# A change to a kernel

A Trainium2 kernel in raw Bass. Each change is traced through the code before it is run; then its result is given, and at the end why.

## The inputs

From the reference program:

~~~python
kernel_name = 'mk_flamingo_gated_d2_seqx_r4_046ee8'
~~~

The reference program's inputs, by name, type and shape:

~~~text
x: float32 [8, 256, 512]
ctx_2048: float32 [8, 256, 512]
g_xattn: float32 [2]
g_ffn: float32 [2]
L0_xattn_wq: float32 [512, 2048]
L0_xattn_wk: float32 [512, 512]
L0_xattn_wv: float32 [512, 512]
L0_xattn_wo: float32 [2048, 512]
L0_xattn_wk_ctx: float32 [512, 512]
L0_xattn_wv_ctx: float32 [512, 512]
L0_xattn_q_norm_w: float32 [128]
L0_xattn_k_norm_w: float32 [128]
L0_ffn_w_gate: float32 [512, 2048]
L0_ffn_w_up: float32 [512, 2048]
L0_ffn_w_down: float32 [2048, 512]
L1_ffn_w1: float32 [2048, 512]
L1_ffn_b1: float32 [2048]
L1_ffn_w2: float32 [512, 2048]
L1_ffn_b2: float32 [512]
~~~

## The kernel

This version passes the check below. Parts that the changes do not touch are left out, as marked.

~~~python
from contextlib import ExitStack
import numpy as np
import concourse.bass as bass
from concourse import mybir
F32 = mybir.dt.float32
F32R = mybir.dt.float32r
BF16 = mybir.dt.bfloat16
I32 = mybir.dt.int32
ALU = mybir.AluOpType
ACT = mybir.ActivationFunctionType
AX_X = mybir.AxisListType.X
P = 128
B, L, D = 8, 256, 512
PAIRS = B // 2
TOK = 2 * L
TT = TOK // P
DC = D // P
HQ, HKV, HD = 16, 4, 128
GROUP = HQ // HKV
INNER = 2048
IC = INNER // P
H1, HD1 = 16, 32
# ... lines 23 to 26 left out
class Counter:
    def __init__(self, sem, per):
        self.sem = sem
        self.per = per
    def start(self, eng):
        eng.sem_inc(self.sem, self.per)
    def at(self, turn, n):
        assert -self.per < n <= self.per
        return self.sem, turn * self.per + (self.per + n)
def wait_apart(eng, steps, turn, n, passed):
    eng.wait_ge(*steps.at(turn, n))
    eng.sem_inc(passed, 1)
# ... lines 39 to 45 left out
    for k, (wh, wl, xh, xl) in enumerate(terms):
        pe.matmul(out, wh, xh, start=(start and k == 0), stop=False)
        pe.matmul(out, wl, xh, start=False, stop=False)
        last = pe.matmul(out, wh, xl, start=False, stop=(stop and k == len(terms) - 1))
    return last
class Alloc:
    def __init__(self, ctx, nc, tag):
        self.ctx, self.nc, self.tag, self.sems = ctx, nc, tag, []
    def sb(self, name, shape, dt=F32):
        return self.ctx.enter_context(self.nc.sbuf_tensor(self.tag + name, shape, dt))
    def bank(self, name, shape=(P, 512), dt=F32):
        return self.ctx.enter_context(self.nc.psum_tensor(self.tag + name, list(shape), dt))
# ... lines 58 to 60 left out
    def counter(self, name, per):
        return Counter(self.sem(name), per)
# ... lines 63 to 65 left out
class WeightSplit:
    def __init__(self, mem, pieces, raw=2):
        self.pieces = pieces
        self.raw = [mem.sb(f"w_raw{i}", [P, 4, 512]) for i in range(raw)] if isinstance(raw, int) else raw
        self.n = len(self.raw)
        self.arrived = [mem.sem(f"w_arrived{i}") for i in range(self.n)]
        self.hi_ready = mem.sem("w_hi_ready")
        self.ready = mem.sem("w_ready")
# ... lines 74 to 80 left out
    def split_hi(self, act, n):
        src, view, hi, lo = self.pieces[n]
        act.wait_ge(self.arrived[n % self.n], 16 * (n // self.n + 1))
        act.activation(hi, view(self.raw[n % self.n]), ACT.Copy).then_inc(self.hi_ready, 1)
    def split_lo(self, dve, n):
        src, view, hi, lo = self.pieces[n]
        dve.wait_ge(self.hi_ready, n + 1)
        dve.tensor_tensor(lo, view(self.raw[n % self.n]), hi.bitcast(F32), ALU.subtract).then_inc(self.ready, 1)
def whole(raw):
    return raw[:]
# ... lines 91 to 145 stand in the diff
    return last
def keys_values(nc, io, c, scr):
    with ExitStack() as ctx:
        mem = Alloc(ctx, nc, "kv_")
        SRC = 2
        w_hi = [mem.sb(f"w_hi{i}", [P, DC, 512], F32R) for i in range(4)]
        w_lo = [mem.sb(f"w_lo{i}", [P, DC, 512], F32R) for i in range(4)]
        wk, wv = [2, 0], [3, 1]
        names = ["L0_xattn_wk_ctx", "L0_xattn_wv_ctx", "L0_xattn_wk", "L0_xattn_wv"]
        weights = WeightSplit(mem, [(io[n].rearrange("(k p) n -> p k n", p=P), whole, w_hi[i][:], w_lo[i][:])
                                    for i, n in enumerate(names)])
        x = mem.sb("x", [P, TT, D])
        cx = mem.sb("cx", [P, TT, D])
# ... lines 159 to 168 left out
        kt = [mem.sb(f"kt{s}", [P, HKV, TOK]) for s in range(SRC)]
# ... lines 170 to 174 left out
        T = [mem.bank(f"T{i}") for i in range(2)]
        K = [mem.bank(f"K{i}") for i in range(2)]
        V = [mem.bank(f"V{i}") for i in range(2)]
        KT = [mem.bank(f"KT{i}") for i in range(2)]
        NB = SRC * DC
        NT = SRC * TT
        x_arrived = mem.counter("x_arrived", 16)
        cx_arrived = mem.counter("cx_arrived", 16)
        T_full = mem.counter("T_full", NB)
        hi_done = mem.counter("hi_done", NB)
        lo_done = mem.counter("lo_done", NB)
# ... lines 186 to 201 left out
        passed = mem.sem("passed")
# ... lines 203 to 205 left out
        ln = LayerNorm(mem, x_arrived, x)
# ... lines 207 to 211 left out
        def _(sp):
            for s in (x_arrived, cx_arrived, xt_stored, *kv_stored):
                s.start(sp)
            def load_cx(turn):
                sp.dma_start(cx[:], io["ctx_2048"][turn]).then_inc(cx_arrived.sem, 16)
            def load_x(turn):
                sp.dma_start(x[:], io["x"][turn]).then_inc(x_arrived.sem, 16)
            sp.dma_start(c.ident[:], io["c_ident"]).then_inc(first_setup, 16)
# ... lines 220 to 223 left out
            sp.dma_start(c.gates[:, 0:2], io["g_xattn"].partition_broadcast(P)).then_inc(setup, 16)
            sp.dma_start(c.gates[:, 2:4], io["g_ffn"].partition_broadcast(P)).then_inc(setup, 16)
# ... lines 226 to 230 left out
            def body(turn, more):
                if more:
                    sp.wait_ge(*T_full.at(turn, DC))
                    load_cx(turn + 1)
                    sp.wait_ge(*ln.xn_ready.at(turn, TT))
# ... lines 236 to 267 left out
        def _(pe):
# ... lines 269 to 271 left out
            def turn_bank(turn, n):
                if n == 0:
                    pe.wait_ge(*cx_arrived.at(turn, 16))
                if n == DC:
                    pe.wait_ge(*ln.xn_ready.at(turn, TT))
                pe.wait_ge(*lo_done.at(turn, n - 1))
                bank_transposes(pe, T[n % 2], cx if n < DC else ln.xn, n % DC, c.ident).then_inc(T_full.sem, 1)
# ... lines 279 to 313 left out
        def _(act):
            for s in (hi_done, sq_done, kt_done, v_hi_done):
                s.start(act)
            def split_hi(turn, n):
                s, k = source(n)
                act.wait_ge(*T_full.at(turn, n + 1))
                if k == 0:
                    act.wait_ge(*V_full.at(turn, n + TT - NT))
                    if s == 0:
                        act.wait_ge(*xt_stored.at(turn, 0))
                act.activation(t_hi[s][:, k, :], T[n % 2][:], ACT.Copy).then_inc(hi_done.sem, 1)
# ... lines 325 to 359 left out
            def split_lo(turn, n):
                s, k = source(n)
                dve.wait_ge(*hi_done.at(turn, n + 1))
                dve.tensor_tensor(t_lo[s][:, k, :], T[n % 2][:], t_hi[s][:, k, :].bitcast(F32),
                                  ALU.subtract).then_inc(lo_done.sem, 1)
# ... lines 365 to 424 left out
def attention(nc, io, c, scr):
    with ExitStack() as ctx:
        mem = Alloc(ctx, nc, "at_")
# ... lines 428 to 440 left out
        qt = [mem.sb(f"qt{i}", [P, GROUP, TOK]) for i in range(2)]
        qv = mem.sb("qv", [P, GROUP * TT])
        rq = [mem.sb(f"rq{i}", [P, GROUP * TT]) for i in range(2)]
        UNITS = HKV * 2 * 2
        S_N = UNITS * GROUP
        nmax = mem.sb("nmax", [P, S_N])
        bias = mem.sb("bias", [P, S_N])
        sums = mem.sb("sums", [P, S_N])
        rsum = mem.sb("rsum", [P, S_N])
        prob = [mem.sb(f"prob{i}", [P, GROUP, 2 * L]) for i in range(2)]
# ... lines 451 to 454 left out
        ot = [mem.sb(f"ot{i}", [P, GROUP, L]) for i in range(2)]
# ... lines 456 to 460 left out
        S = [mem.bank(f"S{i}") for i in range(2)]
        PT = [mem.bank(f"PT{i}") for i in range(2)]
        O = mem.bank("O")
        Q = mem.bank("Q")
        R = mem.bank("R")
# ... lines 466 to 468 left out
        T_N = sum(blocks)
# ... lines 470 to 483 left out
        S_full = mem.counter("S_full", S_N)
        max_done = mem.counter("max_done", S_N)
        bias_done = mem.counter("bias_done", S_N)
        exp_done = mem.counter("exp_done", S_N)
        rsum_done = mem.counter("rsum_done", S_N // 2)
        normed = mem.counter("normed", S_N)
        PT_full = mem.counter("PT_full", T_N)
        pt_hi_done = mem.counter("pt_hi_done", T_N)
        pt_done = mem.counter("pt_done", T_N)
        PV_done = mem.counter("PV_done", T_N)
        o_done = mem.counter("o_done", UNITS)
        o_stored = [mem.counter(f"o_stored{i}", HKV * 32) for i in range(2)]
        setup = mem.sem("setup")
        passed = mem.sem("passed")
# ... lines 498 to 612 left out
            def turn_probs(turn, u, kb):
                e = first[u] + kb
                pe.wait_ge(*pt_done.at(turn, e - 1))
                for h in range(GROUP):
                    if kb == 0:
                        pe.wait_ge(*normed.at(turn, GROUP * u + h + 1))
                    last = pe.transpose(PT[e % 2][:, h * P:(h + 1) * P], prob[u % 2][:, h, kb * P:(kb + 1) * P],
                                        c.ident[:])
                last.then_inc(PT_full.sem, 1)
            def values(turn, u, kb):
                g, b, qb = units[u]
                e = first[u] + kb
                pe.wait_ge(*pt_done.at(turn, e + 1))
                if kb == 0:
                    pe.wait_ge(*o_done.at(turn, u))
                s, at = 1 if kb < 2 else 0, (slice(None), 2 * b + kb % 2, slice(g * HD, (g + 1) * HD))
                three_passes(pe, O[:], [(v_hi[s][at], v_lo[s][at], pt_hi[e % 4][:], pt_lo[e % 4][:])],
                             start=(kb == 0), stop=(kb == blocks[u] - 1)).then_inc(PV_done.sem, 1)
# ... lines 631 to 682 left out
            def keep_probs(turn, u, kb):
                e = first[u] + kb
                act.wait_ge(*PT_full.at(turn, e + 1))
                act.wait_ge(*PV_done.at(turn, e - 3))
                act.activation(pt_hi[e % 4][:], PT[e % 2][:], ACT.Copy).then_inc(pt_hi_done.sem, 1)
# ... lines 688 to 791 left out
def down(nc, io, c, scr, tag, w, gate, x_from, x_to):
    with ExitStack() as ctx:
        mem = Alloc(ctx, nc, tag)
# ... lines 795 to 806 left out
        x_arrived = [mem.counter(f"x_arrived{t}", 16) for t in range(TT)]
        hi_done = mem.counter("hi_done", TT)
        lo_done = mem.counter("lo_done", TT)
        Y_full = mem.counter("Y_full", TT)
        y_done = mem.counter("y_done", TT)
        y_stored = [mem.counter(f"y_stored{t}", 16) for t in range(TT)]
# ... lines 813 to 865 left out
            def split_hi(turn, t):
                act.wait_ge(*a_arrived[t].at(turn, 16))
                act.wait_ge(*Y_full.at(turn, t - 1))
                act.activation(a_hi[t % 2][:], a[t][:], ACT.Copy).then_inc(hi_done.sem, 1)
# ... lines 870 to 880 left out
        def _(dve):
            lo_done.start(dve)
            y_done.start(dve)
            def split_lo(turn, t):
                dve.wait_ge(*hi_done.at(turn, t + 1))
                dve.tensor_tensor(a_lo[t % 2][:], a[t][:], a_hi[t % 2][:].bitcast(F32),
                                  ALU.subtract).then_inc(lo_done.sem, 1)
            def add(turn, t):
# ... lines 889 to 912 left out
def gate_up(nc, io, c, scr):
    with ExitStack() as ctx:
        mem = Alloc(ctx, nc, "gu_")
# ... lines 916 to 930 left out
        T = [mem.bank(f"T{i}") for i in range(DC)]
# ... lines 932 to 936 left out
        x_arrived = mem.counter("x_arrived", 16)
        T_full = mem.counter("T_full", DC)
        hi_done = mem.counter("hi_done", DC)
        lo_done = mem.counter("lo_done", DC)
# ... lines 941 to 948 left out
        ln = LayerNorm(mem, x_arrived, x)
# ... lines 950 to 1002 left out
        def _(act):
            for s in (hi_done, silu_done, size_done):
                s.start(act)
            def split_n(turn):
                act.wait_ge(*U_full.at(turn, 0))
                for n in range(DC):
                    act.wait_ge(*T_full.at(turn, n + 1))
                    act.activation(n_hi[:, n, :], T[n][:], ACT.Copy).then_inc(hi_done.sem, 1)
# ... lines 1011 to 1032 left out
        def _(dve):
            for s in (lo_done, h_done, sparse, ln.stats, ln.xn_ready):
                s.start(dve)
            def split_n(turn):
                for n in range(DC):
                    dve.wait_ge(*hi_done.at(turn, n + 1))
                    dve.tensor_tensor(n_lo[:, n, :], T[n][:], n_hi[:, n, :].bitcast(F32),
                                      ALU.subtract).then_inc(lo_done.sem, 1)
            def product(turn, i):
# ... lines 1042 to 1046 left out
                dve.tensor_tensor(h[q % 2][:, j, :], silu[i % 2][:], U[i % 2][:], ALU.mult).then_inc(h_done.sem, 1)
            def choose(turn, q, step):
# ... lines 1049 to 1052 left out
                def after(n):
# ... lines 1054 to 1069 left out
                if step == 2:
                    after(10)
                    dve.scalar_tensor_tensor(out=hq[:, 0, :], in0=score[:, 0, :], scalar=1.5, in1=hq[:, 0, :],
                                             op0=ALU.is_ge, op1=ALU.mult)
                    done(dve.tensor_tensor(hq[:, 1:3, :], score[:, 1:3, :], hq[:, 1:3, :], ALU.mult))
                    done(dve.scalar_tensor_tensor(out=hq[:, 3, :], in0=score[:, 3, :], scalar=1.5, in1=hq[:, 3, :],
                                                  op0=ALU.is_le, op1=ALU.mult))
            def body(turn, more):
                for i in range(IC):
                    q, j = divmod(i, 4)
                    product(turn, i)
                    if more and i == 4:
                        ln.statistics(dve, turn + 1)
                    if more and i == 8:
                        ln.normalise(dve, turn + 1, T_full.at(turn + 1, 0))
# ... lines 1085 to 1087 left out
                    split_n(turn + 1)
                for step in range(3):
                    choose(turn, NC - 1, step)
            ln.vector(dve, 0, T_full.at(0, 0))
            weights.split_lo(dve, 0)
            weights.split_lo(dve, 1)
            split_n(0)
            for n in range(2, WP):
                weights.split_lo(dve, n)
            turns(dve, body)
# ... lines 1098 to 1112 stand in the diff
        ot = [mem.sb(f"ot{i}", [P, D]) for i in range(2)]
        o = [mem.sb(f"o{i}", [P, D]) for i in range(2)]
        y = mem.sb("y", [P, TT, D])
        after = mem.sb("after", [P, P], I32)
# ... lines 1117 to 1134 stand in the diff
        exp_done = mem.counter("exp_done", NU)
        PT_full = mem.counter("PT_full", NU)
        pt_done = mem.counter("pt_done", NU)
        PV_done = mem.counter("PV_done", NU)
        ot_done = mem.counter("ot_done", TT)
        O_turned = mem.counter("O_turned", TT)
# ... lines 1141 to 1305 stand in the diff
                s.start(dve)
            dve.memset(masked[:], MASKED_L1).then_inc(masks, 1)
            for i in (0, 2):
                dve.memset(S[i][:], MASKED_L1).then_inc(masks, 1)
# ... lines 1310 to 1369 stand in the diff
        w1t = mem.sb("w1t", [P, DC, INNER], BF16)
        w2t = mem.sb("w2t", [P, IC, D], BF16)
        raw = mem.sb("raw", [P, 4, 2048])
        sign = [mem.sb(f"sign{i}", [P, 2048], BF16) for i in range(2)]
        wsum = mem.sb("wsum", [P, 8])
        wsum2 = mem.sb("wsum2", [P, 2])
        wmean = mem.sb("wmean", [P, 2])
        b1 = mem.sb("b1", [P, INNER])
        b2 = mem.sb("b2", [P, D])
        b2g = mem.sb("b2g", [P, D])
        magic = mem.sb("magic", [P, 1])
        gain2 = mem.sb("gain2", [P, 1])
        x = mem.sb("x", [P, TT, D])
        junk = [mem.sb(f"junk{i}", [P, n]) for i, n in enumerate((D, INNER))]
        ss = [mem.sb(f"ss{i}", [P, TT]) for i in range(2)]
        am = [mem.sb(f"am{i}", [P, TT]) for i in range(2)]
        ve = [mem.sb(f"ve{i}", [P, TT]) for i in range(2)]
# ... lines 1387 to 1391 left out
        xs = mem.sb("xs", [P, TT, D])
        xb = mem.sb("xb", [P, TT, D])
# ... lines 1394 to 1401 left out
        HT = [mem.bank(f"HT{i}", (P, 1024), BF16) for i in range(2)]
# ... lines 1403 to 1409 left out
        passed = mem.sem("passed")
        magic_set = mem.sem("magic_set")
        W_sum = mem.sem("W_sum")
        x_arrived = [mem.counter(f"x_arrived{t}", 16) for t in range(TT)]
# ... lines 1414 to 1432 left out
        y_done = mem.counter("y_done", TT)
        y_stored = [mem.counter(f"y_stored{t}", 16) for t in range(TT)]
# ... lines 1435 to 1441 left out
        def _(sp):
# ... lines 1443 to 1453 left out
            def load_x(turn, t):
                sp.wait_ge(*xb_done.at(turn, t + 1 - TT))
                sp.dma_start(x[:, t, :], scr.x[2][turn, :, t, :]).then_inc(x_arrived[t].sem, 16)
            def store_y(turn, t):
                wait_apart(sp, y_done, turn, t + 1, passed)
                sp.dma_start(out[turn, :, t, :], y[:, t, :]).then_inc(y_stored[t].sem, 16)
            def step(back):
                for a in back(0):
                    load_x(*a)
                for a in back(4):
                    store_y(*a)
# ... lines 1465 to 1468 left out
        def _(pool):
# ... lines 1470 to 1475 left out
            def step(back):
                for a in back(0):
                    power(0, x_rinv, x_stat, *a)
                for a in back(1):
                    power(1, h_rinv, h_stat, *a)
            tile_steps(pool, step)
        @block.tensor
        def _(pe):
            for s in (XT_full, H_full, HT_full, Y_full):
                s.start(pe)
            for g in range(16):
                n, part = divmod(g, 2)
# ... lines 1488 to 1526 left out
            def step(back):
                for a in back(0):
                    turn_x(*a)
                for a in back(2):
                    turn_h(*a)
                for a in back(0):
                    first_product(*a)
                for a in back(2):
                    second_product(*a)
            tile_steps(pe, step)
        @block.scalar
        def _(act):
            for s in (x_sq, xt_done, gelu_done, h_sq, h_scaled, ht_done):
                s.start(act)
            def keep_signs(g):
                n, part = divmod(g, 2)
                act.wait_ge(WT_full, g + 1)
                for i in range(2):
                    j = 2 * part + i
                    src = HT[g % 2][:, i * 512:(i + 1) * 512].rearrange("p (k o) -> p k o", k=4)
                    if n < 4:
                        dst = w1t[:, :, (4 * n + j) * P:(4 * n + j + 1) * P]
                    else:
                        dst = w2t[:, 4 * j:4 * j + 4, (n - 4) * P:(n - 3) * P]
# ... lines 1551 to 1672 left out
            def finish(turn, t):
                dve.wait_ge(*Y_full.at(turn, t + 1))
                dve.wait_ge(*y_stored[t].at(turn, 0))
                dve.scalar_tensor_tensor(out=y[:, t, :], in0=Y[:], scalar=from_q[1][:, t:t + 1], in1=xb[:, t, :],
                                         op0=ALU.mult, op1=ALU.add).then_inc(y_done.sem, 1)
# ... lines 1678 to 1694 left out
    def __init__(self, ctx, nc):
        mem = Alloc(ctx, nc, "c_")
        self.ident = mem.sb("ident", [P, P])
        self.ident_bf = mem.sb("ident_bf", [P, P], BF16)
        self.gates = mem.sb("gates", [P, 4])
        self.minus_half = mem.sb("minus_half", [P, 16])
        self.ones = mem.sb("ones", [P, P])
class Scratch:
    def __init__(self, nc, kind="Internal"):
# ... lines 1704 to 1721 left out
    after = np.arange(L)[None, :] > np.arange(L)[:, None]
# ... lines 1723 to 1731 left out
def build(nc, io, out, stages=(1, 2, 3, 4, 5, 6, 7), kind="Internal"):
    io = dict(io)
    for n in ("x", "ctx_2048"):
        io[n] = io[n].rearrange("(q a) (b p) d -> q p (a b) d", a=2, p=P)
# ... lines 1736 to 1738 left out
        scr = Scratch(nc, kind)
# ... lines 1740 to 1760 left out
    arrays, io = {}, {}
    for name in _INS:
        arrays[f"in_{name}_dram"] = a = _np.ascontiguousarray(inputs[name])
        io[name] = nc.dram_tensor(f"in_{name}_dram", a.shape, _mybir.dt.from_np(a.dtype), kind="ExternalInput").ap()
    for name, a in shape_constants().items():
        arrays[f"in_{name}_dram"] = a
        io[name] = nc.dram_tensor(f"in_{name}_dram", a.shape, _mybir.dt.from_np(a.dtype), kind="ExternalInput").ap()
# ... lines 1768 to 1771 left out
~~~

## The check

Each version is built for the chip and then run in the instruction-level simulator with its race detector on. The run must end, and the outputs must be finite and agree with the reference within bounds. A version can fail by a data race, a semaphore race, a deadlock, NaN or inf, wrong values, a read of memory that it has not written, or a refusal by the build. The simulator fills memory that was never written with NaN and refuses most reads of bytes that still belong to an earlier tile. The race detector takes semaphore waits and drains, with what follows from them, as order. Queue order serves between TensorE's matmuls and transposes, except in the row-tile case below; on another engine it does not order a compute instruction's write after an earlier compute instruction's read, whatever the distance. It also counts as data races, when nothing orders them, two engines on one PSUM bank and 32-partition quadrant, reads included; two matmuls from different row tiles of one tiling mode into one bank and quadrant; and two Pool instructions in which different Q7 cores both read or both write the same 16 partitions, the cores being counted from each operand's start partition. A wait on an engine's compute instruction covers its earlier compute instructions. Most reads of SBUF or PSUM bytes last written under another tensor's name are refused, padding included.

## Change 1, to the kernel above

~~~diff
--- before.py
+++ after.py
@@ -91,55 +91,57 @@
 def every_fourth(raw):
     return raw[:].rearrange("p k (q j) -> p k j q", j=4)
 class LayerNorm:
-    def __init__(self, mem, x_arrived, x, spread=1):
-        self.x_arrived, self.x, self.spread = x_arrived, x, spread
-        self.xn = mem.sb("xn", [P, TT, D])
-        self.bn = mem.sb("bn", [P, TT, 6])
-        self.mv = mem.sb("mv", [P, TT, 2])
-        self.ve = mem.sb("ve", [P, TT])
-        self.rstd = mem.sb("rstd", [P, TT])
-        self.stats = mem.counter("ln_stats", 2 * TT + 1)
-        self.rstd_ready = mem.counter("ln_rstd_ready", 1)
-        self.xn_ready = mem.counter("xn_ready", TT)
+    def __init__(self, mem, x_arrived, x, spread=1, tiles=TT, parts=1):
+        self.x_arrived, self.x, self.spread, self.tiles = x_arrived, x, spread, tiles
+        self.xn = mem.sb("xn", [P, tiles, D])
+        self.bn = mem.sb("bn", [P, tiles, 6])
+        self.mv = mem.sb("mv", [P, tiles, 2])
+        self.ve = mem.sb("ve", [P, tiles])
+        self.rstd = mem.sb("rstd", [P, tiles])
+        self.steps = 2 * tiles + 1
+        self.stats = mem.counter("ln_stats", self.steps * parts)
+        self.rstd_ready = mem.counter("ln_rstd_ready", parts)
+        self.xn_ready = mem.counter("xn_ready", tiles * parts)
         self.passed = mem.sem("ln_passed")
-    def statistics(self, dve, turn):
-        dve.wait_ge(*self.x_arrived.at(turn, self.x_arrived.per))
-        for t in range(TT):
+    def statistics(self, dve, turn, part=0):
+        base = self.steps * part
+        dve.wait_ge(*self.x_arrived.at(turn, 16 * (part + 1)))
+        for t in range(self.tiles):
             dve.bn_stats(self.bn[:, t, :], self.x[:, t, :]).then_inc(self.stats.sem, 1)
-        for t in range(TT):
-            wait_apart(dve, self.stats, turn, TT, self.passed)
+        for t in range(self.tiles):
+            wait_apart(dve, self.stats, turn, base + self.tiles, self.passed)
             dve.bn_aggr(self.mv[:, t, :], self.bn[:, t, :]).then_inc(self.stats.sem, 1)
-        dve.wait_ge(*self.stats.at(turn, 2 * TT))
+        dve.wait_ge(*self.stats.at(turn, base + 2 * self.tiles))
         dve.tensor_scalar(self.ve[:], self.mv[:, :, 1], EPS_LN, float(self.spread), ALU.add,
                           ALU.mult).then_inc(self.stats.sem, 1)
-    def normalise(self, dve, turn, xn_free):
-        dve.wait_ge(*self.rstd_ready.at(turn, 1))
+    def normalise(self, dve, turn, xn_free, part=0):
+        dve.wait_ge(*self.rstd_ready.at(turn, part + 1))
         dve.wait_ge(*xn_free)
-        for t in range(TT):
+        for t in range(self.tiles):
             dve.tensor_scalar(self.xn[:, t, :], self.x[:, t, :], self.mv[:, t, 0:1], self.rstd[:, t:t + 1],
                               ALU.subtract, ALU.mult).then_inc(self.xn_ready.sem, 1)
     def vector(self, dve, turn, xn_free):
         self.statistics(dve, turn)
         self.normalise(dve, turn, xn_free)
-    def gpsimd(self, pool, turn, minus_half):
-        pool.wait_ge(*self.stats.at(turn, 2 * TT + 1))
-        pool.tensor_tensor(self.rstd[:], self.ve[:], minus_half[:, 0:TT], ALU.pow).then_inc(self.rstd_ready.sem, 1)
+    def gpsimd(self, pool, turn, minus_half, part=0):
+        pool.wait_ge(*self.stats.at(turn, self.steps * (part + 1)))
+        pool.tensor_tensor(self.rstd[:], self.ve[:], minus_half[:, 0:self.tiles], ALU.pow).then_inc(self.rstd_ready.sem, 1)
 def turns(eng, body):
     with eng.Fori(0, PAIRS - 1) as turn:
         body(turn, True)
     body(PAIRS - 1, False)
-def tile_steps(eng, step):
+def tile_steps(eng, step, n=TT):
     def steps(turn, before, first, last):
         for t in range(first, last):
             def back(k):
-                if 0 <= t - k < TT:
+                if 0 <= t - k < n:
                     return [(turn, t - k)]
-                return [(before, t - k + TT)] if before is not None and t < k else []
+                return [(before, t - k + n)] if before is not None and t < k else []
             step(back)
-    steps(0, None, 0, TT)
+    steps(0, None, 0, n)
     with eng.Fori(1, PAIRS) as turn:
-        steps(turn, turn - 1, 0, TT)
-    steps(PAIRS - 1, None, TT, 2 * TT)
+        steps(turn, turn - 1, 0, n)
+    steps(PAIRS - 1, None, n, 2 * n)
 def bank_transposes(pe, bank, src, chunk, ident):
     for t in range(TT):
         last = pe.transpose(bank[:, t * P:(t + 1) * P], src[:, t, chunk * P:(chunk + 1) * P], ident[:])
@@ -1098,15 +1100,18 @@
 def cross(nc, io, c, scr):
     with ExitStack() as ctx:
         mem = Alloc(ctx, nc, "x_")
+        QT = L // P
+        xl = mem.sb("xl", [P, QT, D])
         x = mem.sb("x", [P, TT, D])
         cx = mem.sb("cx", [P, TT, D])
-        split = [mem.sb(f"split{i}", [P, H1, 2, 2, HD1], F32R) for i in range(4)]
+        split = [mem.sb(f"split{i}", [P, H1, 2, 2, HD1], F32R) for i in range(2)]
         qt = mem.sb("qt", [P, H1, TOK], F32R)
         kt = mem.sb("kt", [P, H1, TOK], F32R)
         prob = [mem.sb(f"prob{i}", [P, 2, L]) for i in range(4)]
-        pt = [mem.sb(f"pt{i}", [P, 4, P]) for i in range(2)]
+        pt = [mem.sb(f"pt{i}", [P, 4, P]) for i in range(4)]
         HP = H1 // 2
-        NU = TT * HP
+        UB = QT * HP
+        NU = 2 * UB
         nmax = mem.sb("nmax", [P, NU, 2])
         sums = mem.sb("sums", [P, TT, H1])
         rsum = mem.sb("rsum", [P, TT, H1])
@@ -1117,18 +1122,20 @@
         masked = mem.sb("masked", [P, 2 * P])
         ident_r = mem.sb("ident_r", [P, P], F32R)
         S = [mem.bank(f"S{i}") for i in range(4)]
-        PT = [mem.bank(f"PT{i}") for i in range(2)]
+        PT = mem.bank("PT")
+        T = mem.bank("T")
         O = [mem.bank(f"O{i}") for i in range(2)]
-        NS = 2 * TT
+        NS = 2 * QT
         NB = 4 * NS
-        x_arrived = mem.counter("x_arrived", 16)
-        cx_arrived = mem.counter("cx_arrived", 16)
-        hi_done = mem.counter("hi_done", NS)
-        lo_done = mem.counter("lo_done", NS)
-        T_full = mem.counter("T_full", NB)
-        NV = NB // 4
-        t_kept = mem.counter("t_kept", NB - NV)
-        t_kept_dve = mem.counter("t_kept_dve", NV)
+        VB = NB // 4
+        xl_arrived = mem.counter("xl_arrived", 2 * 16)
+        x_arrived = [mem.counter(f"x_arrived{b}", 16) for b in range(2)]
+        cx_arrived = [mem.counter(f"cx_arrived{b}", 16) for b in range(2)]
+        hi_done = mem.counter("hi_done", 2 * NS)
+        lo_done = mem.counter("lo_done", 2 * NS)
+        T_full = mem.counter("T_full", 2 * NB)
+        t_kept = mem.counter("t_kept", 2 * (NB - VB))
+        t_kept_dve = mem.counter("t_kept_dve", 2 * VB)
         S_full = mem.counter("S_full", NU)
         masked_done = mem.counter("masked_done", NU)
         max_done = mem.counter("max_done", NU)
@@ -1141,165 +1148,185 @@
         rsum_done = mem.counter("rsum_done", TT)
         o_done = mem.counter("o_done", TT)
         y_done = mem.counter("y_done", TT)
-        y_stored = mem.counter("y_stored", 16)
+        y_stored = [mem.counter(f"y_stored{b}", 16) for b in range(2)]
         setup = mem.sem("setup")
         masks = mem.sem("masks")
         passed = mem.sem("passed")
-        ln = LayerNorm(mem, x_arrived, x, spread=HD1)
+        ln = LayerNorm(mem, xl_arrived, xl, spread=HD1, tiles=QT, parts=2)
         ctx.callback(mem.end)
         block = ctx.enter_context(nc.Block())
-        def place(u):
-            return u // (2 * HP), u // 2 % HP, u % 2
-        def kept(n):
-            if n < NB // 2 or n % 2 == 0:
-                return t_kept, n + 1 if n < NB // 2 else NB // 2 + (n - NB // 2) // 2 + 1
-            return t_kept_dve, (n - NB // 2) // 2 + 1
+        split_at = {1: 0, 4: 1, 8: 2, 11: 3}
+        banks_at = {u: [u - 2] for u in range(2, 10)}
+        banks_at.update({10: [8, 9], 11: [10], 12: [11], 13: [12, 13], 14: [14], 15: [15]})
+        def kept(b, n):
+            if n < 0:
+                b, n = b - 1, n + NB
+            if n % 4 == 3:
+                return t_kept_dve, VB * b + n // 4 + 1
+            return t_kept, (NB - VB) * b + n - n // 4 + 1
+        def lagging(back, u, k):
+            if u >= k:
+                return [(turn, UB * b + u - k) for turn, b in back(1)]
+            return [(turn, UB * (b + 1) + u - k) for turn, b in back(2)]
         @block.sync
         def _(sp):
-            x_arrived.start(sp)
-            cx_arrived.start(sp)
+            for s in (xl_arrived, *x_arrived, *cx_arrived, *y_stored):
+                s.start(sp)
             sp.dma_start(after[:], io["c_after"][:, 0, 0:P]).then_inc(setup, 16)
-            with sp.Fori(0, PAIRS) as turn:
-                sp.wait_ge(*PV_done.at(turn, 0))
-                sp.dma_start(cx[:], io["ctx_2048"][turn]).then_inc(cx_arrived.sem, 16)
-                sp.wait_ge(*y_done.at(turn, 0))
-                sp.dma_start(x[:], scr.x[1][turn]).then_inc(x_arrived.sem, 16)
+            def step(back):
+                for turn, b in back(0):
+                    own = slice(QT * b, QT * (b + 1))
+                    wait_apart(sp, ln.xn_ready, turn, QT * b, passed)
+                    sp.dma_start(xl[:], scr.x[1][turn, :, own, :]).then_inc(xl_arrived.sem, 16)
+                    wait_apart(sp, PV_done, turn, UB * (b + 1) - NU, passed)
+                    sp.dma_start(cx[:, own, :], io["ctx_2048"][turn, :, own, :]).then_inc(cx_arrived[b].sem, 16)
+                for turn, b in back(2):
+                    own = slice(QT * b, QT * (b + 1))
+                    wait_apart(sp, y_done, turn, QT * (b + 1), passed)
+                    sp.dma_start(scr.x[2][turn, :, own, :], y[:, own, :]).then_inc(y_stored[b].sem, 16)
+                for turn, b in back(0):
+                    own = slice(QT * b, QT * (b + 1))
+                    wait_apart(sp, y_done, turn, QT * (b + 1) - TT, passed)
+                    sp.dma_start(x[:, own, :], scr.x[1][turn, :, own, :]).then_inc(x_arrived[b].sem, 16)
+            tile_steps(sp, step, 2)
+            for s in y_stored:
+                sp.wait_ge(s.sem, 16 * (PAIRS + 1))
         @block.gpsimd
         def _(pool):
             ln.rstd_ready.start(pool)
-            with pool.Fori(0, PAIRS) as turn:
-                ln.gpsimd(pool, turn, c.minus_half)
+            def step(back):
+                for turn, b in back(0):
+                    ln.gpsimd(pool, turn, c.minus_half, b)
+            tile_steps(pool, step, 2)
         @block.tensor
         def _(pe):
             for s in (T_full, S_full, PT_full, PV_done, O_turned):
                 s.start(pe)
             pe.wait_ge(masks, 4)
-            with pe.Fori(0, PAIRS) as turn:
-                for n in range(NB):
-                    tile, part = divmod(n, 4)
-                    if part == 0:
-                        pe.wait_ge(*lo_done.at(turn, tile + 1))
-                    if n < 2:
-                        pe.wait_ge(*pt_done.at(turn, n - 1))
-                    else:
-                        counter, value = kept(n - 2)
+            def turn_bank(turn, b, n):
+                i, part = divmod(n, 4)
+                if part == 0:
+                    pe.wait_ge(*lo_done.at(turn, NS * b + i + 1))
+                counter, value = kept(b, n - 1)
+                pe.wait_ge(*counter.at(turn, value))
+                for j in range(4):
+                    last = pe.transpose(T[:, j * P:(j + 1) * P].bitcast(F32R),
+                                        split[i % 2][:, 4 * part + j, :, :, :].rearrange("p a b d -> p (a b d)"),
+                                        ident_r[:])
+                last.then_inc(T_full.sem, 1)
+            def scores(turn, u):
+                b, hp, qb = u // UB, u // 2 % HP, u % 2
+                if u % UB == 0:
+                    for n in (NB - 2, NB - 1):
+                        counter, value = kept(b, n)
                         pe.wait_ge(*counter.at(turn, value))
-                    for i in range(4):
-                        last = pe.transpose(PT[n % 2][:, i * P:(i + 1) * P].bitcast(F32R),
-                                            split[tile % 4][:, 4 * part + i, :, :, :].rearrange("p a b d -> p (a b d)"),
-                                            ident_r[:])
-                    last.then_inc(T_full.sem, 1)
-                def scores(u):
-                    b, hp, qb = place(u)
-                    t = 2 * b + qb
-                    pe.wait_ge(*exp_done.at(turn, u - 3))
-                    n = (qb + 1) * P
-                    for a in range(2):
-                        last = pe.matmul(S[u % 4][:, a * L:a * L + n], qt[:, 2 * hp + a, t * P:(t + 1) * P],
-                                         kt[:, 2 * hp + a, b * L:b * L + n], start=True, stop=True)
-                    last.then_inc(S_full.sem, 1)
-                def turn_probs(u):
-                    pe.wait_ge(*exp_done.at(turn, u + 1))
-                    if u < 2:
-                        counter, value = kept(NB - 2 + u)
-                        pe.wait_ge(*counter.at(turn, value))
-                    else:
-                        pe.wait_ge(*pt_done.at(turn, u - 1))
-                    for a in range(2):
-                        for kb in range(2):
-                            last = pe.transpose(PT[u % 2][:, (2 * a + kb) * P:(2 * a + kb + 1) * P],
-                                                prob[u % 4][:, a, kb * P:(kb + 1) * P], c.ident[:])
-                    last.then_inc(PT_full.sem, 1)
-                def values(u):
-                    b, hp, qb = place(u)
-                    pe.wait_ge(*pt_done.at(turn, u + 1))
-                    if hp == 0:
-                        pe.wait_ge(*o_done.at(turn, 2 * b + qb - 1))
-                    for a in range(2):
-                        head = 2 * hp + a
-                        rows = slice(head % 4 * HD1, (head % 4 + 1) * HD1)
-                        for kb in range(2):
-                            last = pe.matmul(O[qb][rows, head // 4 * P:(head // 4 + 1) * P],
-                                             cx[:, 2 * b + kb, head * HD1:(head + 1) * HD1], pt[u % 2][:, 2 * a + kb, :],
-                                             start=(kb == 0), stop=(kb == 1))
-                    last.then_inc(PV_done.sem, 1)
-                def turn_outputs(t):
-                    pe.wait_ge(*ot_done.at(turn, t + 1))
-                    for k in range(DC):
-                        last = pe.transpose(O[t % 2][:, k * P:(k + 1) * P], ot[t % 2][:, k * P:(k + 1) * P], c.ident[:])
-                    last.then_inc(O_turned.sem, 1)
-                for n in (NB - 2, NB - 1):
-                    counter, value = kept(n)
-                    pe.wait_ge(*counter.at(turn, value))
-                for u in range(NU + 4):
-                    if u < NU:
-                        scores(u)
-                    if 3 <= u < NU + 3:
-                        turn_probs(u - 3)
-                    if u >= 4:
-                        if u - 4 == 2 * HP:
-                            turn_outputs(0)
-                            turn_outputs(1)
-                        values(u - 4)
-                turn_outputs(2)
-                turn_outputs(3)
+                pe.wait_ge(*exp_done.at(turn, u - 3))
+                n, at = (qb + 1) * P, b * L + qb * P
+                for a in range(2):
+                    last = pe.matmul(S[u % 4][:, a * L:a * L + n], qt[:, 2 * hp + a, at:at + P],
+                                     kt[:, 2 * hp + a, b * L:b * L + n], start=True, stop=True)
+                last.then_inc(S_full.sem, 1)
+            def turn_probs(turn, u):
+                pe.wait_ge(*exp_done.at(turn, u + 1))
+                pe.wait_ge(*pt_done.at(turn, u))
+                for a in range(2):
+                    for kb in range(2):
+                        last = pe.transpose(PT[:, (2 * a + kb) * P:(2 * a + kb + 1) * P],
+                                            prob[u % 4][:, a, kb * P:(kb + 1) * P], c.ident[:])
+                last.then_inc(PT_full.sem, 1)
+            def values(turn, u):
+                b, hp, qb = u // UB, u // 2 % HP, u % 2
+                pe.wait_ge(*pt_done.at(turn, u + 1))
+                if hp == 0:
+                    pe.wait_ge(*o_done.at(turn, QT * b + qb - 1))
+                for a in range(2):
+                    head = 2 * hp + a
+                    rows = slice(head % 4 * HD1, (head % 4 + 1) * HD1)
+                    for kb in range(2):
+                        last = pe.matmul(O[qb][rows, head // 4 * P:(head // 4 + 1) * P],
+                                         cx[:, QT * b + kb, head * HD1:(head + 1) * HD1], pt[u % 4][:, 2 * a + kb, :],
+                                         start=(kb == 0), stop=(kb == 1))
+                last.then_inc(PV_done.sem, 1)
+            def turn_outputs(turn, t):
+                pe.wait_ge(*ot_done.at(turn, t + 1))
+                for k in range(DC):
+                    last = pe.transpose(O[t % 2][:, k * P:(k + 1) * P], ot[t % 2][:, k * P:(k + 1) * P], c.ident[:])
+                last.then_inc(O_turned.sem, 1)
+            def step(back):
+                for u in range(UB):
+                    banks = [(turn, b, n) for turn, b in back(0) for n in banks_at.get(u, [])]
+                    for a in lagging(back, u, 0):
+                        scores(*a)
+                    for a in banks[:1]:
+                        turn_bank(*a)
+                    for a in lagging(back, u, 3):
+                        turn_probs(*a)
+                    if u == 5:
+                        for turn, b in back(2):
+                            turn_outputs(turn, QT * b)
+                            turn_outputs(turn, QT * b + 1)
+                    for a in lagging(back, u, 5):
+                        values(*a)
+                    for a in banks[1:]:
+                        turn_bank(*a)
+            tile_steps(pe, step, 2)
         @block.scalar
         def _(act):
-            for s in (hi_done, t_kept, exp_done, pt_done, ot_done, y_stored):
+            for s in (hi_done, t_kept, exp_done, pt_done, ot_done):
                 s.start(act)
-            with act.Fori(0, PAIRS) as turn:
-                def split_hi(i):
-                    if i == 0:
-                        act.wait_ge(*cx_arrived.at(turn, 16))
-                    if i >= TT:
-                        act.wait_ge(*ln.xn_ready.at(turn, i - TT + 1))
-                    act.wait_ge(*T_full.at(turn, 4 * (i - 3)))
-                    src = (cx if i < TT else ln.xn)[:, i % TT, :].rearrange("p (h a d) -> p h a d", a=1, d=HD1)
-                    dst = split[i % 4][:, :, 0, :, :] if i < TT else split[i % 4][:, :, :, 0, :]
-                    act.activation(dst, src.to_broadcast([P, H1, 2, HD1]), ACT.Copy).then_inc(hi_done.sem, 1)
-                def keep(n):
-                    tile, part = divmod(n, 4)
-                    dst, t = (kt, tile) if tile < TT else (qt, tile - TT)
-                    act.wait_ge(*T_full.at(turn, n + 1))
-                    act.activation(dst[:, 4 * part:4 * part + 4, t * P:(t + 1) * P],
-                                   PT[n % 2][:].rearrange("p (h q) -> p h q", h=4), ACT.Copy).then_inc(t_kept.sem, 1)
-                split_hi(0)
-                split_hi(1)
-                for tile in range(NS):
-                    if tile + 2 < NS:
-                        split_hi(tile + 2)
-                    for part in range(4):
-                        if tile < TT or part % 2 == 0:
-                            keep(4 * tile + part)
-                def keep_probs(u):
-                    act.wait_ge(*PT_full.at(turn, u + 1))
-                    act.wait_ge(*PV_done.at(turn, u - 1))
-                    act.activation(pt[u % 2][:].rearrange("p a q -> p (a q)"), PT[u % 2][:],
-                                   ACT.Copy).then_inc(pt_done.sem, 1)
-                def keep_outputs(t):
-                    act.wait_ge(*PV_done.at(turn, 2 * HP * (t // 2 + 1) - 1 + t % 2))
-                    act.wait_ge(*O_turned.at(turn, t - 1))
-                    act.activation(ot[t % 2][:], O[t % 2][:], ACT.Copy).then_inc(ot_done.sem, 1)
-                for u in range(NU + 3):
-                    if u >= 3:
-                        keep_probs(u - 3)
-                    if u < NU:
-                        b, hp, qb = place(u)
-                        act.wait_ge(*max_done.at(turn, u + 1))
-                        act.wait_ge(*PT_full.at(turn, u - 3))
-                        for a in range(2):
-                            head = 2 * hp + a
-                            last = act.activation(prob[u % 4][:, a, :], S[u % 4][:, a * L:(a + 1) * L], ACT.Exp,
-                                                  bias=nmax[:, u, a:a + 1], accum_out=sums[:, 2 * b + qb, head:head + 1])
-                        last.then_inc(exp_done.sem, 1)
-                    if u == 2 * HP + 3:
-                        keep_outputs(0)
-                        keep_outputs(1)
-                keep_outputs(2)
-                keep_outputs(3)
-                act.wait_ge(*y_done.at(turn, TT))
-                act.dma_start(scr.x[2][turn], y[:]).then_inc(y_stored.sem, 16)
-            act.wait_ge(y_stored.sem, 16 * (PAIRS + 1))
+            def split_hi(turn, b, i):
+                at = NS * b + i
+                act.wait_ge(*T_full.at(turn, 4 * (at - 1)))
+                if i < QT:
+                    act.wait_ge(*ln.xn_ready.at(turn, QT * b + i + 1))
+                    src, dst = ln.xn[:, i, :], split[i % 2][:, :, :, 0, :]
+                else:
+                    act.wait_ge(*cx_arrived[b].at(turn, 16))
+                    src, dst = cx[:, QT * b + i - QT, :], split[i % 2][:, :, 0, :, :]
+                act.activation(dst, src.rearrange("p (h a d) -> p h a d", a=1, d=HD1).to_broadcast([P, H1, 2, HD1]),
+                               ACT.Copy).then_inc(hi_done.sem, 1)
+            def keep(turn, b, n):
+                i, part = divmod(n, 4)
+                dst, at = qt if i < QT else kt, b * L + i % QT * P
+                if n == 0:
+                    act.wait_ge(*S_full.at(turn, UB * (b + 1) - NU))
+                act.wait_ge(*T_full.at(turn, NB * b + n + 1))
+                act.activation(dst[:, 4 * part:4 * part + 4, at:at + P], T[:].rearrange("p (h q) -> p h q", h=4),
+                               ACT.Copy).then_inc(t_kept.sem, 1)
+            def exps(turn, u):
+                b, hp, qb = u // UB, u // 2 % HP, u % 2
+                act.wait_ge(*max_done.at(turn, u + 1))
+                act.wait_ge(*PT_full.at(turn, u - 3))
+                for a in range(2):
+                    head = 2 * hp + a
+                    last = act.activation(prob[u % 4][:, a, :], S[u % 4][:, a * L:(a + 1) * L], ACT.Exp,
+                                          bias=nmax[:, u, a:a + 1], accum_out=sums[:, QT * b + qb, head:head + 1])
+                last.then_inc(exp_done.sem, 1)
+            def keep_probs(turn, u):
+                act.wait_ge(*PT_full.at(turn, u + 1))
+                act.wait_ge(*PV_done.at(turn, u - 3))
+                act.activation(pt[u % 4][:].rearrange("p a q -> p (a q)"), PT[:], ACT.Copy).then_inc(pt_done.sem, 1)
+            def keep_outputs(turn, t):
+                act.wait_ge(*PV_done.at(turn, UB * (t // 2 + 1) - 1 + t % 2))
+                act.wait_ge(*O_turned.at(turn, t - 1))
+                act.activation(ot[t % 2][:], O[t % 2][:], ACT.Copy).then_inc(ot_done.sem, 1)
+            def step(back):
+                for u in range(UB):
+                    for a in lagging(back, u, 3):
+                        keep_probs(*a)
+                    if u == 5:
+                        for turn, b in back(2):
+                            keep_outputs(turn, QT * b)
+                            keep_outputs(turn, QT * b + 1)
+                    for a in lagging(back, u, 0):
+                        exps(*a)
+                    for turn, b in back(0):
+                        if u in split_at:
+                            split_hi(turn, b, split_at[u])
+                        for n in banks_at.get(u, []):
+                            if n % 4 != 3:
+                                keep(turn, b, n)
+            tile_steps(act, step, 2)
         @block.vector
         def _(dve):
             for s in (lo_done, t_kept_dve, masked_done, max_done, rsum_done, o_done, y_done, ln.stats, ln.xn_ready):
@@ -1310,60 +1337,63 @@
             dve.tensor_copy(ident_r[:], c.ident[:]).then_inc(masks, 1)
             dve.wait_ge(masks, 4)
             dve.wait_ge(setup, 16)
-            with dve.Fori(0, PAIRS) as turn:
-                def split_lo(i):
-                    dve.wait_ge(*hi_done.at(turn, i + 1))
-                    src = (cx if i < TT else ln.xn)[:, i % TT, :].rearrange("p (h a d) -> p h a d", a=1, d=HD1)
-                    hi = split[i % 4][:, :, 0, :, :] if i < TT else split[i % 4][:, :, :, 0, :]
-                    lo = split[i % 4][:, :, 1, :, :] if i < TT else split[i % 4][:, :, :, 1, :]
-                    dve.tensor_tensor(lo, src.to_broadcast([P, H1, 2, HD1]), hi.bitcast(F32),
-                                      ALU.subtract).then_inc(lo_done.sem, 1)
-                def keep(n):
-                    tile, part = divmod(n, 4)
-                    dve.wait_ge(*T_full.at(turn, n + 1))
-                    dve.tensor_copy(qt[:, 4 * part:4 * part + 4, (tile - TT) * P:(tile - TT + 1) * P],
-                                    PT[n % 2][:].rearrange("p (h q) -> p h q", h=4)).then_inc(t_kept_dve.sem, 1)
-                split_lo(0)
-                split_lo(1)
-                ln.vector(dve, turn, T_full.at(turn, 0))
-                split_lo(2)
-                split_lo(3)
-                split_lo(TT)
-                for t in range(TT):
-                    if t + 1 < TT:
-                        split_lo(TT + t + 1)
-                    keep(NB // 2 + 4 * t + 1)
-                    keep(NB // 2 + 4 * t + 3)
-                def maximum(u):
-                    b, hp, qb = place(u)
-                    bank = S[u % 4][:].rearrange("p (a l) -> p a l", a=2)
-                    wait_apart(dve, S_full, turn, u + 1, passed)
-                    dve.copy_predicated(bank[:, :, qb * P:(qb + 1) * P],
-                                        after[:].rearrange("p (a l) -> p a l", a=1).to_broadcast([P, 2, P]),
-                                        masked[:].rearrange("p (a l) -> p a l", a=2)).then_inc(masked_done.sem, 1)
-                    dve.wait_ge(*masked_done.at(turn, u + 1))
-                    dve.tensor_reduce(nmax[:, u, :], bank, AX_X, ALU.max, negate=True).then_inc(max_done.sem, 1)
-                def finish(t):
-                    dve.wait_ge(*exp_done.at(turn, 2 * HP * (t // 2 + 1) - 1 + t % 2))
-                    dve.reciprocal(rsum[:, t, :], sums[:, t, :]).then_inc(rsum_done.sem, 1)
-                    dve.wait_ge(*O_turned.at(turn, t + 1))
-                    dve.wait_ge(*rsum_done.at(turn, t + 1))
-                    dve.tensor_tensor(o[t % 2][:].rearrange("p (h d) -> p h d", h=H1),
-                                      O[t % 2][:].rearrange("p (h d) -> p h d", h=H1),
-                                      rsum[:, t, :].rearrange("p (h a) -> p h a", a=1).to_broadcast([P, H1, HD1]),
-                                      ALU.mult).then_inc(o_done.sem, 1)
-                    if t == 0:
-                        dve.wait_ge(*y_stored.at(turn, 0))
-                    dve.wait_ge(*o_done.at(turn, t + 1))
-                    dve.scalar_tensor_tensor(out=y[:, t, :], in0=o[t % 2][:], scalar=c.gates[:, 1:2], in1=x[:, t, :],
-                                             op0=ALU.mult, op1=ALU.add).then_inc(y_done.sem, 1)
-                for u in range(NU):
-                    maximum(u)
-                    if u == 2 * HP + 4:
-                        finish(0)
-                        finish(1)
-                finish(2)
-                finish(3)
+            def split_lo(turn, b, i):
+                dve.wait_ge(*hi_done.at(turn, NS * b + i + 1))
+                if i < QT:
+                    src, hi, lo = ln.xn[:, i, :], split[i % 2][:, :, :, 0, :], split[i % 2][:, :, :, 1, :]
+                else:
+                    src, hi, lo = cx[:, QT * b + i - QT, :], split[i % 2][:, :, 0, :, :], split[i % 2][:, :, 1, :, :]
+                dve.tensor_tensor(lo, src.rearrange("p (h a d) -> p h a d", a=1, d=HD1).to_broadcast([P, H1, 2, HD1]),
+                                  hi.bitcast(F32), ALU.subtract).then_inc(lo_done.sem, 1)
+            def keep(turn, b, n):
+                i, part = divmod(n, 4)
+                dst, at = qt if i < QT else kt, b * L + i % QT * P
+                dve.wait_ge(*T_full.at(turn, NB * b + n + 1))
+                dve.tensor_copy(dst[:, 4 * part:4 * part + 4, at:at + P],
+                                T[:].rearrange("p (h q) -> p h q", h=4)).then_inc(t_kept_dve.sem, 1)
+            def maximum(turn, u):
+                qb = u % 2
+                bank = S[u % 4][:].rearrange("p (a l) -> p a l", a=2)
+                wait_apart(dve, S_full, turn, u + 1, passed)
+                dve.copy_predicated(bank[:, :, qb * P:(qb + 1) * P],
+                                    after[:].rearrange("p (a l) -> p a l", a=1).to_broadcast([P, 2, P]),
+                                    masked[:].rearrange("p (a l) -> p a l", a=2)).then_inc(masked_done.sem, 1)
+                dve.wait_ge(*masked_done.at(turn, u + 1))
+                dve.tensor_reduce(nmax[:, u, :], bank, AX_X, ALU.max, negate=True).then_inc(max_done.sem, 1)
+            def finish(turn, t):
+                dve.wait_ge(*exp_done.at(turn, UB * (t // 2 + 1) - 1 + t % 2))
+                dve.reciprocal(rsum[:, t, :], sums[:, t, :]).then_inc(rsum_done.sem, 1)
+                dve.wait_ge(*O_turned.at(turn, t + 1))
+                dve.wait_ge(*rsum_done.at(turn, t + 1))
+                dve.tensor_tensor(o[t % 2][:].rearrange("p (h d) -> p h d", h=H1),
+                                  O[t % 2][:].rearrange("p (h d) -> p h d", h=H1),
+                                  rsum[:, t, :].rearrange("p (h a) -> p h a", a=1).to_broadcast([P, H1, HD1]),
+                                  ALU.mult).then_inc(o_done.sem, 1)
+                if t % 2 == 0:
+                    dve.wait_ge(*x_arrived[t // 2].at(turn, 16))
+                    dve.wait_ge(*y_stored[t // 2].at(turn, 0))
+                dve.wait_ge(*o_done.at(turn, t + 1))
+                dve.scalar_tensor_tensor(out=y[:, t, :], in0=o[t % 2][:], scalar=c.gates[:, 1:2], in1=x[:, t, :],
+                                         op0=ALU.mult, op1=ALU.add).then_inc(y_done.sem, 1)
+            def step(back):
+                for u in range(UB):
+                    for a in lagging(back, u, 0):
+                        maximum(*a)
+                    if u == 5:
+                        for turn, b in back(2):
+                            finish(turn, QT * b)
+                            finish(turn, QT * b + 1)
+                    for turn, b in back(0):
+                        if u == 0:
+                            ln.statistics(dve, turn, b)
+                        if u == 1:
+                            ln.normalise(dve, turn, lo_done.at(turn, NS * b), b)
+                        if u in split_at:
+                            split_lo(turn, b, split_at[u])
+                        for n in banks_at.get(u, []):
+                            if n % 4 == 3:
+                                keep(turn, b, n)
+            tile_steps(dve, step, 2)
 def quantised_ffn(nc, io, c, scr, out):
     with ExitStack() as ctx:
         mem = Alloc(ctx, nc, "f_")
~~~

### Trace

1. The diff, hunk by hunk.
- `LayerNorm`: gains `tiles` and `parts`; `xn`, `bn`, `mv`, `ve`, `rstd` are sized by `tiles`. Counters become `ln_stats` (`steps * parts`), `ln_rstd_ready` (`parts`) and `xn_ready` (`tiles * parts`).
- `tile_steps`: gains `n`.
- `cross` allocations: adds `xl`; `split` 4 to 2, `pt` 2 to 4, `PT` 2 banks to 1, new bank `T`; `UB`=16, `NU`=32, `NS`=4, `NB`=16, `VB`=4; arrival and store counters per batch.
- `cross` engine bodies: all become a three-stage pipeline over batches (prepare, scores, finish), with `lagging`, `split_at`, `banks_at` and `kept(b, n)`. The `y` store moves from ScalarE to SP.

2. Defaults for the other kernels. With `tiles=TT, parts=1`, `steps`=9, the stats waits are 4, 8 and 9, and the arrival wait is `16 * (part + 1)`=16, equal to the old `per`. `tile_steps` with n=4 is unchanged. Closed.

3. Space. PSUM: S 4, PT 1, T 1, O 2 make 8 banks. SBUF falls: `split` loses 16 KiB, `xn` loses 4 KiB, `xl` and `pt` gain 4 KiB each. Closed.

4. Loop indices. With n=2, t=0 and 1 of the prologue give `back(0)`=(0,0),(0,1) and `back(1)`=[],(0,0). In the loop at t=0, `back(1)`=(turn-1,1) and `back(2)`=(turn-1,0); at t=1, (turn,0) and (turn-1,1). The epilogue at t=2 gives `back(1)`=1, `back(2)`=0; at t=3, [] and 1. `lagging` with k=3, u=0 gives unit 16(b+1)-3, the tail of the older batch. Every unit therefore runs once, the last tail in t=3. Closed.

5. LayerNorm with parts. Can `xl` be overwritten while read? SP does `wait_apart(sp, ln.xn_ready, turn, QT * b, passed)` first; values 4turn+4 and 4turn+6 mean the previous part is normalised. Only one DMA is in flight on `xl_arrived`, so 16 and 32 are unambiguous. `bn_aggr` of part 1 rewrites `mv`, read by VectorE's earlier `normalise`; queue order does not serve, but the wait on `xl_arrived` follows that `xn_ready`. `bn` is covered by the wait for base+4, `ve` and `rstd` by `rstd_ready`. `xn` waits `lo_done.at(turn, NS * b)`, which covers the last `split_lo` and through `hi_done` every `split_hi`. Ordered.

6. `split` and `T`. `split_hi` for at=4b+i waits `T_full` 4(at-1), the end of tile at-2, the earlier owner of `split[i % 2]`. i=0 gives -4 against per 32, legal for the assert. `split_lo` follows `hi_done`. `kept(b,-1)` becomes `t_kept_dve` 4(b-1)+3+1=4b; n=0 gives `t_kept` 12b+1, n=4 gives 12b+4, n=14 gives 12b+12. Each bank waits for the previous one, so T never meets a reader and writer together. Both layouts, `[:, :, :, 0/1, :]` and `[:, :, 0/1, :, :]`, fill all four cells.

7. `qt` and `kt`. `keep` at n=0 waits `S_full` 16(b+1)-32: b=0 is -16, b=1 is 0, the previous pair's scores of this half. VectorE's `keep(3)` has no such wait; does it race? `T_full` for bank 3 follows `kept` 2, which follows ScalarE's wait. No. Scores wait banks 14 and 15, whose completions cover earlier banks on each engine.

8. Attention buffers.
- `S[u % 4]` waits `exp_done` u-3, exactly unit u-4. The upper half for qb=0 is still `S[0]` and `S[2]`, which are memset.
- `prob[u % 4]` waits `PT_full` u-3.
- The one `PT` bank waits `pt_done` u, the copy of unit u-1.
- `pt[u % 4]` waits `PV_done` u-3.
- Unit 14 ends O[0], hence `PV_done` 15 for t=0, and 16 for t=1. `turn_outputs` waits `ot_done`; the next batch's values wait `o_done` 2b+qb-1. At b=1, qb=0 this is 1, finish of t=0. Right.
- Each values group finishes its two kb matmuls before the next head starts, so a start that clears the bits leaves completed data alone, as the Trainium skill states on PSUM.

9. VectorE and ScalarE hazards across batches. `o[t % 2]` is rewritten by `finish(t)` after being read by `finish(t-2)`. `finish(t)` waits for `exp_done` at the end of its batch, which follows `max_done` of maximums issued after the previous finish at u=5; in the last step those are u=6..15 of t=2. Ordered. `sums` of the next pair starts one step after that finish, and `exps` waits `max_done` from later maximums. `rsum` and `nmax` close the same way.

10. DMA reuse in steady step s. `cx[:, own]` waits `PV_done` 16(b+1)-32, batch s-2 of the same half; its split reads precede those values. `x[:, own]` waits `y_done` 2(b+1)-4. `y` waits `y_stored[t // 2].at(turn, 0)` at the even tile, and the store waits both tiles. Each in-flight slot has its own semaphore; the final value 16(PAIRS+1) is start plus four stores.

11. Can the engines block each other? In step s, SP loads `xl` early, before the `PV_done` wait that TensorE meets at u=4. `cx` is first needed by `split_hi` i=2 at u=8. `finish` at u=5 needs `turn_outputs` at TensorE u=5. That needs bank 3, whose `kept` 2 comes from ScalarE u=4. It also needs `ot_done`, where ScalarE first needs `PT_full` of unit 2, issued by TensorE before `turn_outputs`. VectorE's `keep(3)` stands after `finish` and is needed only at u=6. At u=1, VectorE issues `maximum` before `normalise`, so ScalarE's `exps` gets through to `split_hi(0)` before `split_lo(0)` waits. At u=10, banks 8 and 9: bank 9 is in `banks[1:]` and waits for `keep(8)`, which ScalarE reaches after `keep_probs` and `exps`, both served by earlier TensorE instructions. u=13 is alike. No cycle.

12. SP order: the store of s-2 waits for `finish` at u=5, then `x` for s is loaded, needed only in step s+2. The next `xl` follows it and VectorE needs it in step s+1. No cycle.

13. `passed` is now incremented by SP and VectorE. Could a wait be met by mixed increments? The printed lines of `cross` never wait on it; `mem.end` is left out. Starts moved: SP starts `xl_arrived`, `x_arrived`, `cx_arrived`, `y_stored`; ScalarE drops `y_stored`; pool starts `rstd_ready`. Each counter has one start.

14. Weighing: no fault is found. The riskiest new accesses are the single `PT` bank, closed by `pe.wait_ge(*pt_done.at(turn, u))`, and the `cx` half reloaded mid-pipeline, closed by the `PV_done` wait for 16(b+1)-32. The remaining risk is an overlooked cycle or an unseen builder rule. The forecast is a pass.

Verdict before the run: it passes the check (chance of passing: 88 in 100).

### Result

The version passed the check.

## Why change 1 passed

A near version failed with a data race:

~~~text
RaceCondition: Single-core race (core 0)
WRITE(x_pt0) without proper synchronization with prior op READ(x_pt0) which is PE instruction #8053, but this WRITE is only synchronized with PE instructions through #8052.
Prior Instruction I-11764 :  PE Matmult wait:S[x_pt_done]>=R[PE_tmp_11704] out=[dt.float32@x_O0_set+33152:[[512, 32], [1, 128]]] in=[dt.float32@x_pt0_set:[[512, 128], [1, 128]], dt.float32@x_cx_set+1472:[[2048, 128], [1, 32]]] start_tensor_calc=True stop_tensor_calc=False tile_size=(128, 32) tile_position=(0, 64) 
[cut]
~~~

From that version to this one:

~~~diff
--- before.py
+++ after.py
@@ -1109,5 +1109,5 @@
         kt = mem.sb("kt", [P, H1, TOK], F32R)
         prob = [mem.sb(f"prob{i}", [P, 2, L]) for i in range(4)]
-        pt = [mem.sb(f"pt{i}", [P, 4, P]) for i in range(3)]
+        pt = [mem.sb(f"pt{i}", [P, 4, P]) for i in range(4)]
         HP = H1 // 2
         UB = QT * HP
@@ -1245,5 +1245,5 @@
                     for kb in range(2):
                         last = pe.matmul(O[qb][rows, head // 4 * P:(head // 4 + 1) * P],
-                                         cx[:, QT * b + kb, head * HD1:(head + 1) * HD1], pt[u % 3][:, 2 * a + kb, :],
+                                         cx[:, QT * b + kb, head * HD1:(head + 1) * HD1], pt[u % 4][:, 2 * a + kb, :],
                                          start=(kb == 0), stop=(kb == 1))
                 last.then_inc(PV_done.sem, 1)
@@ -1305,6 +1305,6 @@
             def keep_probs(turn, u):
                 act.wait_ge(*PT_full.at(turn, u + 1))
-                act.wait_ge(*PV_done.at(turn, u - 2))
-                act.activation(pt[u % 3][:].rearrange("p a q -> p (a q)"), PT[:], ACT.Copy).then_inc(pt_done.sem, 1)
+                act.wait_ge(*PV_done.at(turn, u - 3))
+                act.activation(pt[u % 4][:].rearrange("p a q -> p (a q)"), PT[:], ACT.Copy).then_inc(pt_done.sem, 1)
             def keep_outputs(turn, t):
                 act.wait_ge(*PV_done.at(turn, UB * (t // 2 + 1) - 1 + t % 2))
~~~

TensorE now issues `turn_probs` of unit 0 before `values` of units 30 and 31 of the previous pair, so the `PT_full` wait in `keep_probs` does not cover those reads of `pt`. With the near version's depth of 3, where units 30 and 31 are the last readers of `pt[0]` and `pt[1]`, the `PV_done` wait must cover the slot where `u` restarts. `Counter.at` turns a non-positive `n` into a count of the previous turn, with `NU`=32. Here unit 0 writes `pt[0]` and waits `PV_done.at(turn, -3)`, which covers 29 units, 0 to 28; the last earlier reader of `pt[0]` is unit 28. The depth 4 divides 32, so the wait and the slot agree across the wrap.

In the near version the depth was 3 and 32 leaves 2. Unit 0 waited `PV_done.at(turn, u - 2)`, which covers units 0 to 29, but `pt[0]` was last read by unit 30. The message fits that unit: `x_O0_set`, `tile_position=(0, 64)`, and `x_cx_set+1472`, which is 2·512 + 448, chunk 2 and head 14, hence b=1, hp=7, qb=0. Its matmul is #8053, and the write was synchronised only through #8052. Unit 1 against unit 31 on `pt[1]` had the same gap, by the code.

The deciding rule comes from the check: the race detector takes semaphore waits as order. The slot arithmetic comes from the code.

On a chip. No chip run of this version is shown, and a pass in the simulator leaves that open.

The trace in hindsight. The forecast was right. The run proved no conclusion false, but two reasons do not hold by the code. Step 5 gives `rstd_ready` as what covers `rstd`; that counter orders VectorE's read after Pool's write, while Pool's rewrite is kept behind the earlier `normalise` by its wait on `stats`, which follows `xl_arrived` and so `xn_ready`. Step 9 says that `nmax` closes the same way as `sums`; `maximum` is in fact kept behind the earlier `exps` by `S_full`, which follows TensorE's wait on `exp_done`. Step 8 decided the relevant place, but only by restating that `pt[u % 4]` waits `PV_done` u-3; it never worked out the wrap, where unit 0 must be matched with unit 28, nor that 4 divides 32. Step 14 ranked the `PT` bank and the `cx` reload as riskiest and passed over the `pt` rotation, which the near version broke. The pass settles, for the simulator, the doubts about a cycle in steps 11 and 12 and about a builder rule in step 14. Step 13 noted that `mem.end` is left out, so its closing of `passed` rests partly on an unprinted line.

To carry over. When a loop that restarts its unit index is pipelined across turns, check each rotating buffer at the wrap: the slot `u % depth` and the wait `u - depth + 1` name the same earlier unit only if the depth divides the units per turn.
